# A change to a kernel

A Trainium2 kernel in Tile for eight cores. Each change is traced through the code before it is run; then its result is given, and at the end why.

## The inputs

From the reference program:

~~~python
kernel_name = 'mk_vit_tower_d1_tok_img256_r4_f01844'
~~~

The reference program's inputs, by name, type and shape, before any split over the cores:

~~~text
x: bfloat16 [128, 64, 64, 3]
L0_tok_fc0_w: bfloat16 [3, 32]
L0_tok_fc0_b: bfloat16 [32]
L0_tok_ln0_g: bfloat16 [32]
L0_tok_ln0_b: bfloat16 [32]
L0_tok_w1r: bfloat16 [4, 32, 32, 12, 12]
L0_tok_w1i: bfloat16 [4, 32, 32, 12, 12]
L0_tok_w2r: bfloat16 [4, 32, 32, 12, 12]
L0_tok_w2i: bfloat16 [4, 32, 32, 12, 12]
L0_tok_conv_w: bfloat16 [4, 32, 32]
L0_tok_conv_b: bfloat16 [4, 32]
L0_tok_ln_g: bfloat16 [4, 32]
L0_tok_ln_b: bfloat16 [4, 32]
L0_tok_fc1_w: bfloat16 [32, 128]
L0_tok_fc1_b: bfloat16 [128]
L0_tok_fc2_w: bfloat16 [128, 64]
L0_tok_fc2_b: bfloat16 [64]
L0_tok_fc3_w: bfloat16 [64, 1]
L0_tok_fc3_b: bfloat16 [1]
L0_attn_Wq: bfloat16 [64, 64]
L0_attn_bq: bfloat16 [64]
L0_attn_Wk: bfloat16 [64, 64]
L0_attn_bk: bfloat16 [64]
L0_attn_Wv: bfloat16 [64, 64]
L0_attn_bv: bfloat16 [64]
L0_attn_Wo: bfloat16 [64, 64]
L0_attn_bo: bfloat16 [64]
L0_ffn_gamma: bfloat16 [64]
L0_ffn_beta: bfloat16 [64]
L0_ffn_Wr: bfloat16 [64, 8]
L0_ffn_br: bfloat16 [8]
L0_ffn_W1: bfloat16 [8, 64, 128]
L0_ffn_b1: bfloat16 [8, 128]
L0_ffn_W2: bfloat16 [8, 128, 64]
L0_ffn_b2: bfloat16 [8, 64]
~~~

## The kernel

This version passes the check below. Parts that the changes do not touch are left out, as marked.

~~~python
import numpy as np
import concourse.bass as bass
from concourse import mybir
_N_CORES = 8
dt = mybir.dt
F16, BF, F32, I32 = dt.float16, dt.bfloat16, dt.float32, dt.int32
AF = mybir.ActivationFunctionType
ALU = mybir.AluOpType
AX = mybir.AxisListType
EPS = 1e-5
def input_shard_spec():
    return {"x": (("core_a", "core_b", "hbm"), None, None, None)}
def _consts():
    c = {}
    n = np.arange(64)
    ky = np.arange(12)
    kx = np.r_[np.arange(12), np.arange(52, 64)]
    p = np.arange(128)
    ident = np.eye(128)
    perm = np.zeros((128, 128))
    j = np.arange(128)
    perm[(j % 4) * 32 + j // 4, j] = 1.0
# ... lines 23 to 45 left out
    i2 = np.zeros((2, 64, 4, 64))
# ... lines 47 to 50 left out
    off = {}
    def put(name, a):
        nonlocal pack
        b = np.zeros((128, a.shape[1]))
        b[:a.shape[0]] = a
        off[name] = (pack.shape[1], a.shape[1])
        pack = np.concatenate([pack, b], 1)
# ... lines 58 to 67 left out
    put("cr", np.tile(np.eye(32) - 1 / 32, (1, 4)))
# ... lines 69 to 81 left out
    return c
def kernel(tc, ins, outs):
    from contextlib import ExitStack
    with ExitStack() as es:
        _body(es, tc, ins, outs)
def _body(es, tc, ins, outs):
    nc = tc.nc
    sb = lambda name, bufs=1: es.enter_context(tc.sbuf_pool(name=name, bufs=bufs))
    cons = sb("cons")
    yhp = sb("yhp")
    work = sb("work")
    psY = es.enter_context(tc.psum_pool(name="psY", bufs=2))
    psM = es.enter_context(tc.psum_pool(name="psM", bufs=3))
    psV = es.enter_context(tc.psum_pool(name="psV", bufs=1))
    drp = es.enter_context(tc.tile_pool(name="drp", bufs=1, space=bass.MemoryType.DRAM))
    act, dve, pool, pe, sp = nc.scalar, nc.vector, nc.gpsimd, nc.tensor, nc.sync
    C = _consts()
    d16 = nc.inline_tensor(C["f16"], name="kc16")
    dbf = nc.inline_tensor(C["bf"], name="kcbf")
    d32 = nc.inline_tensor(C["f32"], name="kc32")
    c16 = cons.tile(list(C["f16"].shape), F16, name="c16")
    cbf = cons.tile(list(C["bf"].shape), BF, name="cbf")
    id32 = cons.tile([128, 128], F32, name="id32")
    X = work.tile([128, 8, 192], BF, name="X", tag="P", bufs=2)
    xv = ins["x"].rearrange("(h bb tb b) y x c -> h b bb tb y (x c)", h=2, bb=2, tb=2, b=2)
    for h in range(2):
        for bb in range(2):
# ... lines 109 to 112 left out
    sp.dma_start(out=cbf[:], in_=dbf[:, :])
    sp.dma_start(out=c16[:], in_=d16[:, :])
    sp.dma_start(out=id32[:], in_=d32[:, :])
    K = lambda n: c16[:, C["off"][n][0]:C["off"][n][0] + C["off"][n][1]]
    ind = cbf[:, 388:392]
    W0t = work.tile([97, 32], BF, name="W0t")
    sp.dma_start(out=W0t[0:96, :], in_=ins["L0_tok_fc0_w"][:, :].unsqueeze(0).to_broadcast([32, 3, 32]))
    sp.dma_start(out=W0t[96:97, :], in_=ins["L0_tok_fc0_b"][:].unsqueeze(0))
    VR = work.tile([26, 128], BF, name="VR")
    def vrow(r, v, k, rep):
        sp.dma_start(out=VR[r:r + k, :].rearrange("k (r f) -> k r f", r=rep),
                     in_=v.unsqueeze(1).to_broadcast([k, rep, 128 // rep]))
# ... lines 125 to 129 left out
    vrow(11, ins["L0_ffn_b1"][:, :], 8, 1)
    vrow(19, ins["L0_tok_fc2_b"][:].unsqueeze(0), 1, 2)
    vrow(20, ins["L0_attn_bq"][:].unsqueeze(0), 1, 2)
    vrow(21, ins["L0_attn_bk"][:].unsqueeze(0), 1, 2)
    vrow(22, ins["L0_tok_conv_b"][:, :], 4, 4)
    cw4 = work.tile([32, 4, 4, 32], BF, name="cw4", tag="Bt")
    for q in range(4):
        sp.dma_start(out=cw4[:, :, q, :], in_=ins["L0_tok_conv_w"].rearrange("l o c -> o l c"))
    Wt = cons.tile([128, 2, 36, 2, 128], BF, name="Wt")
    pool.memset(Wt[:].rearrange("p a b c d -> p (a b c d)").bitcast(I32), 0)
    def load_w(l):
        raw = work.tile([128, 32, 12, 12], BF, name="raw", tag="raw")
        for s in range(2):
            for ci, nm in enumerate("ri"):
                r0 = (s * 2 + ci) * 32
                sp.dma_start(out=raw[r0:r0 + 32].rearrange("i o x y -> i (o x y)"),
                             in_=ins[f"L0_tok_w{s + 1}{nm}"][l].rearrange("i o x y -> i (o x y)"))
        Rr = work.tile([128, 4, 36, 32], BF, name="Rr", tag="Rr")
        for q in range(4):
            pool.tensor_copy(Rr[:, q].rearrange("p (a x) o -> p a x o", a=3),
                             raw[:].rearrange("p o x (a q) -> p q a x o", q=4)[:, q])
        return Rr
    def scatter_w(Rr):
        for q in range(4):
            for s in range(2):
                for ci in range(2):
                    r0 = (s * 2 + ci) * 32
                    sp.dma_start(out=Wt[q * 32:q * 32 + 32, s, :, ci, q * 32:q * 32 + 32], in_=Rr[r0:r0 + 32, q])
    Rr0 = load_w(0)
    scatter_w(Rr0)
    f1w = work.tile([128, 128], BF, name="f1w")
    for q in range(4):
        sp.dma_start(out=f1w[q * 32:q * 32 + 32, :], in_=ins["L0_tok_fc1_w"][:, :])
    f2w = cons.tile([128, 64], BF, name="f2w")
    sp.dma_start(out=f2w[:], in_=ins["L0_tok_fc2_w"][:, :])
    f3w = cons.tile([128, 2], BF, name="f3w")
    pool.memset(f3w[:], 0.0)
    for q in range(2):
        sp.dma_start(out=f3w[q * 64:q * 64 + 64, q:q + 1], in_=ins["L0_tok_fc3_w"][:, :])
    f3b = cons.tile([128, 1], BF, name="f3b")
    sp.dma_start(out=f3b[:], in_=ins["L0_tok_fc3_b"][:].unsqueeze(0).to_broadcast([128, 1]))
    BD = work.tile([128, 4, 128], BF, name="BD", tag="M")
    pool.memset(BD[:], 0.0)
    for i, nm in enumerate(("Wq", "Wk", "Wv", "Wo")):
        for t in range(2):
            sp.dma_start(out=BD[t * 64:t * 64 + 64, i, t * 64:t * 64 + 64], in_=ins["L0_attn_" + nm][:, :])
    rows = cons.tile([128, 4, 64], BF, name="rows")
    for i, nm in enumerate(("L0_attn_bv", "L0_attn_bo", "L0_ffn_gamma", "L0_ffn_beta")):
        sp.dma_start(out=rows[:, i, :], in_=ins[nm][:].unsqueeze(0).to_broadcast([128, 64]))
    brr = cons.tile([128, 8], BF, name="brr")
    sp.dma_start(out=brr[:], in_=ins["L0_ffn_br"][:].unsqueeze(0).to_broadcast([128, 8]))
    W1 = cons.tile([128, 8, 128], BF, name="W1")
    for t in range(2):
        sp.dma_start(out=W1[t * 64:t * 64 + 64], in_=ins["L0_ffn_W1"].rearrange("e d h -> d e h"))
    W2 = cons.tile([128, 8, 64], BF, name="W2")
    sp.dma_start(out=W2[:], in_=ins["L0_ffn_W2"].rearrange("e h d -> h e d"))
    b2r = cons.tile([1, 512], BF, name="b2r")
    sp.dma_start(out=b2r[:], in_=ins["L0_ffn_b2"].rearrange("e d -> (e d)").unsqueeze(0))
    WrB = work.tile([128, 16], BF, name="WrB")
    pool.memset(WrB[:], 0.0)
    for t in range(2):
        sp.dma_start(out=WrB[t * 64:t * 64 + 64, t * 8:t * 8 + 8], in_=ins["L0_ffn_Wr"][:, :])
    W0c = work.tile([97, 32], F32, name="W0c")
    mu = work.tile([97, 1], F32, name="mu")
    dve.tensor_reduce(out=mu[:], in_=W0t[:], axis=AX.X, op=ALU.add)
    dve.tensor_scalar(out=mu[:], in0=mu[:], scalar1=1 / 32, scalar2=None, op0=ALU.mult)
    dve.tensor_scalar(out=W0c[:], in0=W0t[:], scalar1=mu[:], scalar2=None, op0=ALU.subtract)
    W0e = cons.tile([97, 32, 32], F16, name="W0e")
    dve.tensor_tensor(out=W0e[:], in0=W0c[:].unsqueeze(1).to_broadcast([97, 32, 32]),
                      in1=K("w0m")[0:97].unsqueeze(2).to_broadcast([97, 32, 32]), op=ALU.mult)
    xT = cons.tile([97, 2, 8, 2, 64], BF, name="xT")
    pool.memset(xT[96:97], 1.0)
    for yh in range(2):
        for tb in range(2):
            ps = psM.tile([128, 512], F32, name="psx", tag="m")
            for c in range(3):
                o = 3 * (tb * 64 + yh * 32) + 2 - c
                pe.matmul(ps[0:96, :], lhsT=cbf[:, o:o + 96], rhs=X[:, :, c::3], start=(c == 0), stop=(c == 2))
            act.copy(out=xT[0:96, yh, :, tb, :], in_=ps[0:96, :].rearrange("p (a b) -> p a b", b=64))
    VC = cons.tile([128, 26], F32, name="VC")
    ps = psM.tile([128, 512], F32, name="psv", tag="m")
    pe.matmul(ps[:, 0:26], lhsT=VR[:], rhs=K("id")[0:26, 0:26], start=True, stop=True)
    dve.tensor_copy(VC[:], ps[:, 0:26])
    CW = cons.tile([128, 4, 128], F16, name="CW")
    ps = psM.tile([128, 512], F32, name="psc", tag="m")
    for l in range(4):
        pe.matmul(ps[:, l * 128:l * 128 + 128], lhsT=cw4[:, l].rearrange("o q c -> o (q c)"), rhs=K("cr")[0:32, :],
                  start=True, stop=True)
    dve.tensor_tensor(out=CW[:], in0=ps[:].rearrange("p (l f) -> p l f", l=4),
                      in1=K("bd").unsqueeze(1).to_broadcast([128, 4, 128]), op=ALU.mult)
    cbias = cons.tile([128, 4], F32, name="cbias")
    dve.tensor_scalar(out=cbias[:], in0=VC[:, 22:26], scalar1=8.0, scalar2=None, op0=ALU.mult)
    F1W = cons.tile([128, 128], F16, name="F1W")
    dve.tensor_scalar(out=F1W[:], in0=f1w[:], scalar1=VC[:, 5:6], scalar2=None, op0=ALU.mult)
    b3c = work.tile([32, 1], BF, name="b3c")
    dve.tensor_copy(b3c[:], VC[0:32, 9:10])
    ps = psM.tile([128, 512], F32, name="psb", tag="m")
    pe.matmul(ps[:, 0:1], lhsT=f1w[0:32, :], rhs=b3c[:], start=True, stop=True)
    f1b = cons.tile([128, 1], F32, name="f1b")
    dve.tensor_tensor(out=f1b[:], in0=ps[:, 0:1], in1=VC[:, 10:11], op=ALU.add)
    AW = cons.tile([128, 4, 128], BF, name="AW")
    idb = work.tile([128, 128], BF, name="idb")
    dve.tensor_copy(idb[:], K("id"))
    ps = psM.tile([128, 512], BF, name="psw", tag="m")
    for i in range(4):
        pe.transpose(ps[:, i * 128:i * 128 + 128], BD[:, i], idb[:])
    dve.tensor_copy(AW[:].rearrange("p a b -> p (a b)"), ps[:])
    WrF = cons.tile([128, 16], F32, name="WrF")
    dve.tensor_copy(WrF[:], WrB[:])
    one64 = cons.tile([128, 64], F32, name="one64")
    pool.memset(one64[:], 1.0)
    one1 = cons.tile([1, 128], BF, name="one1")
    pool.memset(one1[:], 1.0)
    YH = [yhp.tile([128, 8192], F16, name=f"yh{h}") for h in range(2)]
    CP = [cons.tile([96, 64, 32], F16, name=f"cp{h}") for h in range(2)]
    for h in range(2):
        pool.memset(CP[h][:, 48:64, :], 0.0)
    Hs = [None, None]
    def newton(pfx, v, shape, out):
        x = work.tile(shape, F32, name=pfx + "x", tag=pfx + "x", bufs=2)
        t = work.tile(shape, F32, name=pfx + "t", tag=pfx + "t", bufs=2)
        dve.tensor_scalar(out=t[:].bitcast(I32), in0=v.bitcast(I32), scalar1=1, scalar2=None, op0=ALU.logical_shift_right)
        dve.tensor_scalar(out=x[:].bitcast(I32), in0=t[:].bitcast(I32), scalar1=-1.0, scalar2=float(0x5F3759DF),
                          op0=ALU.mult, op1=ALU.add)
        for it in range(2):
            dve.tensor_tensor(out=t[:], in0=x[:], in1=x[:], op=ALU.mult)
            dve.scalar_tensor_tensor(out=t[:], in0=t[:], scalar=-0.5, in1=v, op0=ALU.mult, op1=ALU.mult)
            dve.scalar_tensor_tensor(out=(out if it == 1 else x[:]), in0=t[:], scalar=1.5, in1=x[:], op0=ALU.add, op1=ALU.mult)
    def y_mm(hf, l, qd, t, ps):
        if l < 0:
            for k in range(4):
                yp = t * 4 + k
                yh, ylo = yp // 8, yp % 8
                i = hf * 4 + qd * 2
                pe.matmul(ps[:, k * 256:k * 256 + 256],
                          lhsT=W0e[:, ylo * 4:ylo * 4 + 4, :].rearrange("p a b -> p (a b)"),
                          rhs=xT[:, yh, i:i + 2, :, :].rearrange("p a b c -> p (a b c)"), start=(k % 2 == 0), stop=(k % 2 == 1))
            return
        H = Hs[hf]
        for k2 in range(2):
            c0 = qd * 4096 + t * 1024 + k2 * 512
            pe.matmul(ps[:, k2 * 512:k2 * 512 + 512], lhsT=CW[:, l, :], rhs=YH[hf][:, c0:c0 + 512], start=True, stop=False)
            for k in range(2):
                yp = t * 4 + k2 * 2 + k
                r = qd * 64 + yp * 4
                pe.matmul(ps[:, k2 * 512 + k * 256:k2 * 512 + k * 256 + 256],
                          lhsT=H[:, r:r + 4, :].rearrange("p a b -> p (a b)"), rhs=K("i2"), start=False, stop=(k == 1))
    def ln_block(hf, l):
        yh = YH[hf]
        for qd in range(2):
            vp = psV.tile([128, 512], F32, name="vp", tag="v")
            for t2 in range(2):
                for t in (t2 * 2, t2 * 2 + 1):
                    ps = psY.tile([128, 1024], F32, name="psy", tag="y")
                    y_mm(hf, l, qd, t, ps)
                    c0 = qd * 4096 + t * 1024
                    act.copy(out=yh[:, c0:c0 + 1024], in_=ps[:])
                    yield
                c0 = qd * 4096 + t2 * 2048
                for t in range(2):
                    sq = work.tile([128, 1024], BF, name="sq", tag="sq", bufs=3)
                    s0 = c0 + t * 1024
                    (pool if l >= 0 and t2 * 2 + t in (1, 3) else dve).tensor_tensor(out=sq[:], in0=yh[:, s0:s0 + 1024], in1=yh[:, s0:s0 + 1024], op=ALU.mult)
                    for k in range(8):
                        ch = t2 * 16 + t * 8 + k
                        pe.matmul(vp[:, ch:128:32], lhsT=sq[:, k * 128:k * 128 + 128], rhs=ind, start=(ch == 0), stop=(ch == 31))
                    yield
            v = work.tile([128, 128], F32, name="v", tag="v", bufs=2)
            dve.tensor_scalar(out=v[:], in0=vp[:, 0:128], scalar1=EPS, scalar2=None, op0=ALU.add)
            r16 = work.tile([128, 128], F16, name="r16", tag="r16", bufs=2)
            newton("n", v[:], [128, 128], r16[:])
            pt = psV.tile([128, 1024], F16, name="prt", tag="v")
            pe.transpose(pt[:, 0:128], r16[:], K("id"))
            rT = work.tile([128, 128], F16, name="rT", tag="rT", bufs=2)
            dve.tensor_copy(rT[:], pt[:, 0:128])
            yield
            rd = drp.tile([128, 128], F16, name="rd", tag="rd", bufs=4)
            sp.dma_start(out=rd[:], in_=rT[:])
            for t2 in range(2):
                c0 = qd * 4096 + t2 * 2048
                rB = work.tile([128, 2048], F16, name="rB", tag="rB", bufs=3)
                sp.dma_start(out=rB[:], in_=rd[:].rearrange("(b c) f -> b (c f)", b=4)[:, t2 * 2048:t2 * 2048 + 2048]
                             .unsqueeze(1).to_broadcast([4, 32, 2048]))
                dve.tensor_tensor(out=yh[:, c0:c0 + 2048], in0=yh[:, c0:c0 + 2048], in1=rB[:], op=ALU.mult)
                if l < 0:
                    dve.tensor_scalar(out=yh[:, c0:c0 + 2048], in0=yh[:, c0:c0 + 2048], scalar1=VC[:, 0:1], scalar2=VC[:, 1:2],
                                      op0=ALU.mult, op1=ALU.add)
                elif l < 3:
                    act.activation(out=yh[:, c0:c0 + 2048], in_=yh[:, c0:c0 + 2048], func=AF.Gelu,
                                   scale=VC[:, 2 + l:3 + l], bias=VC[:, 6 + l:7 + l])
                yield
    def spectral(hf, l):
        yh = YH[hf]
        A = work.tile([128, 2, 48, 32], F16, name="A", tag="A")
        Bt = work.tile([128, 3, 72, 8], F16, name="Bt", tag="Bt")
        Ps = [work.tile([128, 32, 2, 64], F16, name="P", tag="P", bufs=2) for _ in range(2)]
        for bb in range(2):
            for b in range(2):
                for yb in range(2):
                    pt = psM.tile([128, 1024], F16, name="ptt", tag="m")
                    for k in range(8):
                        c0 = bb * 4096 + (yb * 8 + k) * 256 + b * 128
                        pe.transpose(pt[:, k * 128:k * 128 + 128], yh[:, c0:c0 + 128], K("perm"))
                    dve.tensor_copy(
                        Ps[bb][:, :, b, yb * 32:yb * 32 + 32].rearrange("p c (k q) -> p k c q", q=4),
                        pt[:].rearrange("p (k c q) -> p k c q", k=8, q=4))
                    yield
            for cg in range(4):
                ps = psM.tile([128, 512], F32, name="pf1", tag="m")
                for c in range(8):
                    pe.matmul(ps[:, c * 48:c * 48 + 48], lhsT=Ps[bb][:, cg * 8 + c].rearrange("p a b -> p (a b)"),
                              rhs=K("df1"), start=(c == 0), stop=(c == 7))
                dve.tensor_copy(A[:, bb, :, cg * 8:cg * 8 + 8], ps[:, 0:384].rearrange("p (c j) -> p j c", j=48))
                yield
            for tb in range(2):
                ps = psM.tile([128, 512], F32, name="pf2", tag="m")
                for a in range(3):
                    for ri, kn in enumerate(("d2r", "d2i")):
                        j0 = tb * 24 + ri * 12 + a * 4
                        pe.matmul(ps[:, a * 144:a * 144 + 144], lhsT=A[:, bb, j0:j0 + 4, :].rearrange("p a b -> p (a b)"),
                                  rhs=K(kn), start=(a == 0 and ri == 0), stop=(a == 2 and ri == 1))
                b0 = tb * 2 + bb
                act.copy(out=Bt[:, :, :, b0::4],
                         in_=ps[:, 0:432].rearrange("p (a k b) -> p a k b", a=3, b=2))
                yield
        M = work.tile([128, 3, 8, 48], F16, name="M", tag="M")
        for a in range(3):
            ps = psM.tile([128, 512], F32, name="pmx", tag="m")
            for kx in range(24):
                s, x = kx // 12, kx % 12
                bv = Bt[:, a, kx * 3:kx * 3 + 3, :].rearrange("p v b -> p (v b)")
                pe.matmul(ps[:, kx * 16:kx * 16 + 16], lhsT=Wt[:, s, a * 12 + x, 0, :], rhs=bv[:, 8:24],
                          start=(kx == 0), stop=False)
# ... lines 363 to 368 left out
        dve.tensor_scalar(out=M[0:32, 0, :, 0:1], in0=M[0:32, 0, :, 0:1], scalar1=cbias[0:32, l:l + 1], scalar2=None, op0=ALU.add)
        cp = CP[hf]
        for a in range(3):
            ps = psM.tile([128, 512], F32, name="pt2", tag="m")
            for g in range(4):
                pe.matmul(ps[0:96, g * 128:g * 128 + 128], lhsT=M[:, a, g * 2:g * 2 + 2, :].rearrange("p a b -> p (a b)"),
                          rhs=K("cmat"), start=(g == 0), stop=(g == 3))
            dve.tensor_copy(cp[:, 0:48, :].rearrange("p (g k) o -> p g k o", g=4)[:, :, a * 4:a * 4 + 4, :],
                            ps[0:96, :].rearrange("p (g k o) -> p g k o", g=4, k=4))
            yield
        H = work.tile([128, 128, 32], F16, name="H", tag=f"H{hf}")
        Hs[hf] = H
        for og in range(8):
            ps = psM.tile([128, 512], F32, name="pi1", tag="m")
            for o in range(4):
                for ri, kn in enumerate(("i1r", "i1i")):
                    pe.matmul(ps[ri * 64:ri * 64 + 64, o * 128:o * 128 + 128], lhsT=cp[:, :, og * 4 + o],
                              rhs=K(kn)[0:96, :], start=(o == 0), stop=(o == 3))
            if og % 2:
# ... lines 388 to 391 left out
    def head(hf):
        yh = YH[hf]
        hT = cons.tile([128, 2, 2, 64], F32, name=f"hT{hf}")
        for bb in range(2):
            for g in range(8):
                c0 = bb * 4096 + g * 512
                G1 = work.tile([128, 4, 512], F16, name="G1", tag=("raw", "Rr")[g % 2])
                G2 = work.tile([128, 2, 512], F16, name="G2", tag="G2", bufs=2)
                for pr in range(2):
                    ps = psY.tile([128, 1024], F32, name="pfc1", tag="y")
                    for k in range(2):
                        q = pr * 2 + k
                        pe.matmul(ps[:, k * 512:k * 512 + 512], lhsT=F1W[q * 32:q * 32 + 32, :],
                                  rhs=yh[q * 32:q * 32 + 32, c0:c0 + 512], start=True, stop=True)
                    act.activation(out=G1[:, pr * 2:pr * 2 + 2, :].rearrange("p a b -> p (a b)"), in_=ps[:], func=AF.Gelu,
                                   bias=f1b[:], scale=1.0)
                ps = psY.tile([128, 1024], F32, name="pfc2", tag="y")
                for pr in range(2):
                    for k in range(2):
                        pe.matmul(ps[k * 64:k * 64 + 64, pr * 512:pr * 512 + 512], lhsT=f2w[:], rhs=G1[:, pr * 2 + k, :],
                                  start=True, stop=True)
                act.activation(out=G2[:].rearrange("p a b -> p (a b)"), in_=ps[:], func=AF.Gelu, bias=VC[:, 19:20], scale=1.0)
                p3 = psM.tile([128, 512], F32, name="pfc3", tag="m")
                for pr in range(2):
                    for yl in range(2):
                        for b in range(2):
                            o = b * 8 + yl * 4 + pr * 2
                            s = yl * 256 + b * 128
                            pe.matmul(p3[:, o:o + 2], lhsT=G2[:, pr, s:s + 128], rhs=f3w[:], start=(pr + yl + b == 0),
# ... lines 421 to 425 left out
    def stats(pfx, xin):
        s = work.tile([128, 4], F32, name=pfx + "s", tag=pfx + "s")
        xc = work.tile([128, 4, 64], F32, name=pfx + "c", tag=pfx + "c")
        sq = work.tile([128, 4, 64], F32, name=pfx + "q", tag=pfx + "q")
        vv = work.tile([128, 4], F32, name=pfx + "v", tag=pfx + "v")
        dve.tensor_reduce(out=s[:], in_=xin, axis=AX.X, op=ALU.add)
        dve.tensor_scalar(out=s[:], in0=s[:], scalar1=1 / 64, scalar2=None, op0=ALU.mult)
        dve.tensor_tensor(out=xc[:], in0=xin, in1=s[:].unsqueeze(2).to_broadcast([128, 4, 64]), op=ALU.subtract)
        dve.tensor_tensor(out=sq[:], in0=xc[:], in1=xc[:], op=ALU.mult)
        dve.tensor_reduce(out=vv[:], in_=sq[:], axis=AX.X, op=ALU.add)
        dve.tensor_scalar(out=vv[:], in0=vv[:], scalar1=1 / 64, scalar2=None, op0=ALU.mult)
        return xc, vv
    bc = lambda a, n=64: a.unsqueeze(2).to_broadcast([128, 4, n])
    row = lambda i: rows[:, i, :].unsqueeze(1).to_broadcast([128, 4, 64])
    def tail(hf, hT):
        wt = lambda shape, dty, nm: work.tile(shape, dty, name=nm, tag="t" + nm)
        xr = wt([128, 4, 64], F32, "xr")
        ps = psM.tile([128, 512], F32, name="pa0", tag="m")
        for bb in range(2):
            pe.transpose(ps[:, bb * 128:bb * 128 + 128], hT[:, bb].rearrange("p a b -> p (a b)"), id32[:])
        dve.tensor_copy(xr[:].rearrange("p a b -> p (a b)"), ps[:, 0:256])
# ... lines 447 to 449 left out
        newton("m", vv[:], [128, 4], rr[:])
        xn = wt([128, 4, 64], F16, "xn")
        dve.tensor_tensor(out=xn[:], in0=xc[:], in1=bc(rr[:]), op=ALU.mult)
        pt = psM.tile([128, 1024], F16, name="pa1", tag="m")
        for bb in range(2):
            pe.transpose(pt[:, bb * 128:bb * 128 + 128], xn[:, bb * 2:bb * 2 + 2, :].rearrange("p a b -> p (a b)"), K("id"))
        xnT = wt([128, 256], F16, "xnT")
        dve.tensor_copy(xnT[:], pt[:, 0:256])
        yield
        QT = wt([128, 256], F32, "QT")
        KT = wt([128, 256], F32, "KT")
        ps = psM.tile([128, 512], F32, name="pa2", tag="m")
        for i in range(2):
            pe.matmul(ps[:, i * 256:i * 256 + 256], lhsT=AW[:, i], rhs=xnT[:], start=(i == 0), stop=(i == 1))
        dve.tensor_scalar(out=QT[:], in0=ps[:, 0:256], scalar1=VC[:, 20:21], scalar2=None, op0=ALU.add)
        dve.tensor_scalar(out=KT[:], in0=ps[:, 256:512], scalar1=VC[:, 21:22], scalar2=None, op0=ALU.add)
        Q2 = work.tile([128, 256], F32, name="Q2", tag="l1q")
# ... lines 467 to 472 left out
        S = work.tile([128, 4, 64], F32, name="S", tag="l1c")
        for tb in range(2):
            r = slice(tb * 64, tb * 64 + 64)
            pv = psM.tile([128, 512], F32, name="pav", tag="m")
            pS = psM.tile([128, 512], F32, name="pas", tag="m")
            for g in range(4):
                pe.matmul(pv[r, g * 64:g * 64 + 64], lhsT=xnT[r, g * 64:g * 64 + 64], rhs=AW[r, 2, tb * 64:tb * 64 + 64],
                          start=(g == 0), stop=(g == 3))
                bb, b = g // 2, g % 2
# ... lines 482 to 498 left out
        dve.reciprocal(out=sm[:], in_=sm[:])
        yield
        Pn = wt([128, 4, 64], F16, "Pn")
        dve.tensor_tensor(out=Pn[:], in0=S[:], in1=bc(sm[:]), op=ALU.mult)
        pt = psM.tile([128, 1024], F16, name="pa3", tag="m")
        for bb in range(2):
            pe.transpose(pt[:, bb * 128:bb * 128 + 128], Pn[:, bb * 2:bb * 2 + 2, :].rearrange("p a b -> p (a b)"), K("id"))
        PT = wt([128, 256], F16, "PT")
        dve.tensor_copy(PT[:], pt[:, 0:256])
        aT = wt([128, 256], F16, "aT")
        for tb in range(2):
            r = slice(tb * 64, tb * 64 + 64)
            pa = psM.tile([128, 512], F32, name="pa4", tag="m")
            for g in range(4):
                cs = slice(g * 64, g * 64 + 64)
                pe.matmul(pa[r, cs], lhsT=V2[r, g, :], rhs=PT[r, cs], start=(g == 0), stop=(g == 3))
            dve.tensor_copy(aT[r, :], pa[r, 0:256])
        ps = psM.tile([128, 512], F32, name="pa5", tag="m")
        for bb in range(2):
            pe.matmul(ps[:, bb * 128:bb * 128 + 128], lhsT=aT[:, bb * 128:bb * 128 + 128], rhs=AW[:, 3], start=(bb == 0),
                      stop=(bb == 1))
        yield
        h2 = work.tile([128, 4, 64], F32, name="h2", tag="tQm")
# ... lines 522 to 536 left out
        un = work.tile([128, 4, 64], F32, name="un", tag="tQT")
        dve.tensor_tensor(out=un[:], in0=xc[:], in1=bc(r2[:]), op=ALU.mult)
        dve.tensor_tensor(out=un[:], in0=un[:], in1=row(2), op=ALU.mult)
        dve.tensor_tensor(out=un[:], in0=un[:], in1=row(3), op=ALU.add)
        ps = psM.tile([128, 512], F32, name="pm0", tag="m")
        for bb in range(2):
            pe.transpose(ps[:, bb * 128:bb * 128 + 128], un[:, bb * 2:bb * 2 + 2, :].rearrange("p a b -> p (a b)"), id32[:])
        uT = work.tile([128, 256], F32, name="uT", tag="tKT")
        u16 = wt([128, 256], F16, "u16")
        dve.tensor_copy(uT[:], ps[:, 0:256])
        act.copy(out=u16[:], in_=uT[:])
        ps = psM.tile([128, 512], F32, name="pm1", tag="m")
        for bb in range(2):
            pe.matmul(ps[:, bb * 16:bb * 16 + 16], lhsT=uT[:, bb * 128:bb * 128 + 128], rhs=WrF[:], start=(bb == 0), stop=(bb == 1))
        yield
        lg = wt([128, 4, 8], F32, "lg")
        dve.tensor_tensor(out=lg[:], in0=ps[:, 0:32].rearrange("p (a b) -> p a b", a=4),
                          in1=brr[:].unsqueeze(1).to_broadcast([128, 4, 8]), op=ALU.add)
        m1 = wt([128, 4], F32, "m1")
# ... lines 556 to 570 left out
        he = work.tile([128, 8, 2, 256], F16, name="he", tag=f"H{hf}")
        for e in range(8):
            for tb in range(2):
                r = slice(tb * 64, tb * 64 + 64)
                ps = psM.tile([128, 512], F32, name="pm2", tag="m")
                pe.matmul(ps[:, 0:256], lhsT=W1[r, e, :], rhs=u16[r, :], start=True, stop=True)
                act.activation(out=he[:, e, tb], in_=ps[:, 0:256], func=AF.Gelu, bias=VC[:, 11 + e:12 + e], scale=1.0)
            yield
        yield
        ob = wt([128, 4, 64], BF, "ob")
        for bb in range(2):
            for tb in range(2):
                ps = psM.tile([128, 512], F32, name="pm3", tag="m")
                pe.matmul(ps[:], lhsT=one1[:], rhs=b2r[:], start=True, stop=False)
                for e in range(8):
                    pe.matmul(ps[:, e * 64:e * 64 + 64], lhsT=he[:, e, tb, bb * 128:bb * 128 + 128], rhs=W2[:, e, :], start=False,
                              stop=(e == 7))
                gi = bb * 2 + tb
                ty = work.tile([128, 8, 64], F32, name="ty", tag="ty", bufs=1)
                dve.tensor_tensor(out=ty[:], in0=ps[:].rearrange("p (e d) -> p e d", e=8),
                                  in1=sel[:, gi, :].unsqueeze(2).to_broadcast([128, 8, 64]), op=ALU.mult)
                tr = work.tile([128, 64], F32, name="tr", tag="tr", bufs=2)
                dve.tensor_reduce(out=tr[:], in_=ty[:].rearrange("p e d -> p d e"), axis=AX.X, op=ALU.add)
                dve.tensor_tensor(out=ob[:, gi, :], in0=tr[:], in1=h2[:, gi, :], op=ALU.add)
        every = cons.tile([128, 8, 256], BF, name=f"every{hf}")
# ... lines 596 to 605 left out
    hTs = [None, None]
    def merge(*gens):
        gens = [[g, n, 0.0] for g, n in gens]
        while gens:
            gens.sort(key=lambda t: t[2] / t[1])
            try:
                next(gens[0][0])
                gens[0][2] += 1
            except StopIteration:
                gens.pop(0)
    LN, SP, HD = 30, 36, 16
    merge((ln_block(0, -1), LN))
    merge((spectral(0, 0), SP), (ln_block(1, -1), LN))
    for l in range(4):
        if l < 3:
# ... lines 621 to 629 left out
~~~

## The check

Each version is built for the chip and then run in the instruction-level simulator with its race detector on. The run must end, and the outputs must be finite and agree with the reference within bounds. A version can fail by a data race, a semaphore race, a deadlock, NaN or inf, wrong values, a read of memory that it has not written, or a refusal by the build. The simulator fills memory that was never written with NaN and refuses most reads of bytes that still belong to an earlier tile. Tile gives a tile its slot at its first write; tiles of one tag take their slots in the order in which the code first writes them, while other ready work may be reordered; a deadlock over slots is found when the kernel is built.

## Change 1, to the kernel above

~~~diff
--- before.py
+++ after.py
@@ -90,8 +90,8 @@
     cons = sb("cons")
     yhp = sb("yhp")
     work = sb("work")
-    psY = es.enter_context(tc.psum_pool(name="psY", bufs=2))
-    psM = es.enter_context(tc.psum_pool(name="psM", bufs=3))
+    psY = es.enter_context(tc.psum_pool(name="psY", bufs=3))
+    psM = es.enter_context(tc.psum_pool(name="psM", bufs=2))
     psV = es.enter_context(tc.psum_pool(name="psV", bufs=1))
     drp = es.enter_context(tc.tile_pool(name="drp", bufs=1, space=bass.MemoryType.DRAM))
     act, dve, pool, pe, sp = nc.scalar, nc.vector, nc.gpsimd, nc.tensor, nc.sync
@@ -132,22 +132,25 @@
     vrow(20, ins["L0_attn_bq"][:].unsqueeze(0), 1, 2)
     vrow(21, ins["L0_attn_bk"][:].unsqueeze(0), 1, 2)
     vrow(22, ins["L0_tok_conv_b"][:, :], 4, 4)
-    cw4 = work.tile([32, 4, 4, 32], BF, name="cw4", tag="Bt")
+    cw4 = work.tile([32, 4, 4, 32], BF, name="cw4", tag="Bt", bufs=2)
     for q in range(4):
         sp.dma_start(out=cw4[:, :, q, :], in_=ins["L0_tok_conv_w"].rearrange("l o c -> o l c"))
     Wt = cons.tile([128, 2, 36, 2, 128], BF, name="Wt")
     pool.memset(Wt[:].rearrange("p a b c d -> p (a b c d)").bitcast(I32), 0)
     def load_w(l):
-        raw = work.tile([128, 32, 12, 12], BF, name="raw", tag="raw")
-        for s in range(2):
-            for ci, nm in enumerate("ri"):
-                r0 = (s * 2 + ci) * 32
-                sp.dma_start(out=raw[r0:r0 + 32].rearrange("i o x y -> i (o x y)"),
-                             in_=ins[f"L0_tok_w{s + 1}{nm}"][l].rearrange("i o x y -> i (o x y)"))
-        Rr = work.tile([128, 4, 36, 32], BF, name="Rr", tag="Rr")
-        for q in range(4):
-            pool.tensor_copy(Rr[:, q].rearrange("p (a x) o -> p a x o", a=3),
-                             raw[:].rearrange("p o x (a q) -> p q a x o", q=4)[:, q])
+        out = []
+        for oh in range(2):
+            raw = work.tile([128, 16, 12, 12], BF, name="raw", tag="raw")
+            for s in range(2):
+                for ci, nm in enumerate("ri"):
+                    r0 = (s * 2 + ci) * 32
+                    sp.dma_start(out=raw[r0:r0 + 32].rearrange("i o x y -> i (o x y)"),
+                                 in_=ins[f"L0_tok_w{s + 1}{nm}"][l, :, oh * 16:oh * 16 + 16].rearrange("i o x y -> i (o x y)"))
+            if oh == 0:
+                Rr = work.tile([128, 4, 36, 32], BF, name="Rr", tag="Rr")
+            for q in range(4):
+                pool.tensor_copy(Rr[:, q, :, oh * 16:oh * 16 + 16].rearrange("p (a x) o -> p a x o", a=3),
+                                 raw[:].rearrange("p o x (a q) -> p q a x o", q=4)[:, q])
         return Rr
     def scatter_w(Rr):
         for q in range(4):
@@ -168,7 +171,7 @@
         sp.dma_start(out=f3w[q * 64:q * 64 + 64, q:q + 1], in_=ins["L0_tok_fc3_w"][:, :])
     f3b = cons.tile([128, 1], BF, name="f3b")
     sp.dma_start(out=f3b[:], in_=ins["L0_tok_fc3_b"][:].unsqueeze(0).to_broadcast([128, 1]))
-    BD = work.tile([128, 4, 128], BF, name="BD", tag="M")
+    BD = work.tile([128, 4, 128], BF, name="BD", tag="M", bufs=2)
     pool.memset(BD[:], 0.0)
     for i, nm in enumerate(("Wq", "Wk", "Wv", "Wo")):
         for t in range(2):
@@ -201,17 +204,17 @@
     pool.memset(xT[96:97], 1.0)
     for yh in range(2):
         for tb in range(2):
-            ps = psM.tile([128, 512], F32, name="psx", tag="m")
+            ps = psM.tile([128, 512], F32, name="psx", tag="m0")
             for c in range(3):
                 o = 3 * (tb * 64 + yh * 32) + 2 - c
                 pe.matmul(ps[0:96, :], lhsT=cbf[:, o:o + 96], rhs=X[:, :, c::3], start=(c == 0), stop=(c == 2))
             act.copy(out=xT[0:96, yh, :, tb, :], in_=ps[0:96, :].rearrange("p (a b) -> p a b", b=64))
     VC = cons.tile([128, 26], F32, name="VC")
-    ps = psM.tile([128, 512], F32, name="psv", tag="m")
+    ps = psM.tile([128, 512], F32, name="psv", tag="m1")
     pe.matmul(ps[:, 0:26], lhsT=VR[:], rhs=K("id")[0:26, 0:26], start=True, stop=True)
     dve.tensor_copy(VC[:], ps[:, 0:26])
     CW = cons.tile([128, 4, 128], F16, name="CW")
-    ps = psM.tile([128, 512], F32, name="psc", tag="m")
+    ps = psM.tile([128, 512], F32, name="psc", tag="m1")
     for l in range(4):
         pe.matmul(ps[:, l * 128:l * 128 + 128], lhsT=cw4[:, l].rearrange("o q c -> o (q c)"), rhs=K("cr")[0:32, :],
                   start=True, stop=True)
@@ -223,14 +226,14 @@
     dve.tensor_scalar(out=F1W[:], in0=f1w[:], scalar1=VC[:, 5:6], scalar2=None, op0=ALU.mult)
     b3c = work.tile([32, 1], BF, name="b3c")
     dve.tensor_copy(b3c[:], VC[0:32, 9:10])
-    ps = psM.tile([128, 512], F32, name="psb", tag="m")
+    ps = psM.tile([128, 512], F32, name="psb", tag="m1")
     pe.matmul(ps[:, 0:1], lhsT=f1w[0:32, :], rhs=b3c[:], start=True, stop=True)
     f1b = cons.tile([128, 1], F32, name="f1b")
     dve.tensor_tensor(out=f1b[:], in0=ps[:, 0:1], in1=VC[:, 10:11], op=ALU.add)
     AW = cons.tile([128, 4, 128], BF, name="AW")
     idb = work.tile([128, 128], BF, name="idb")
     dve.tensor_copy(idb[:], K("id"))
-    ps = psM.tile([128, 512], BF, name="psw", tag="m")
+    ps = psM.tile([128, 512], BF, name="psw", tag="m1")
     for i in range(4):
         pe.transpose(ps[:, i * 128:i * 128 + 128], BD[:, i], idb[:])
     dve.tensor_copy(AW[:].rearrange("p a b -> p (a b)"), ps[:])
@@ -255,36 +258,33 @@
             dve.tensor_tensor(out=t[:], in0=x[:], in1=x[:], op=ALU.mult)
             dve.scalar_tensor_tensor(out=t[:], in0=t[:], scalar=-0.5, in1=v, op0=ALU.mult, op1=ALU.mult)
             dve.scalar_tensor_tensor(out=(out if it == 1 else x[:]), in0=t[:], scalar=1.5, in1=x[:], op0=ALU.add, op1=ALU.mult)
-    def y_mm(hf, l, qd, t, ps):
-        if l < 0:
-            for k in range(4):
-                yp = t * 4 + k
-                yh, ylo = yp // 8, yp % 8
+    def y_mm(hf, l, qd, t, k2, ps):
+        H = Hs[hf]
+        if l >= 0:
+            c0 = qd * 4096 + t * 1024 + k2 * 512
+            pe.matmul(ps[:], lhsT=CW[:, l, :], rhs=YH[hf][:, c0:c0 + 512], start=True, stop=False)
+        for k in range(2):
+            yp = t * 4 + k2 * 2 + k
+            o = ps[:, k * 256:k * 256 + 256]
+            if l < 0:
                 i = hf * 4 + qd * 2
-                pe.matmul(ps[:, k * 256:k * 256 + 256],
-                          lhsT=W0e[:, ylo * 4:ylo * 4 + 4, :].rearrange("p a b -> p (a b)"),
-                          rhs=xT[:, yh, i:i + 2, :, :].rearrange("p a b c -> p (a b c)"), start=(k % 2 == 0), stop=(k % 2 == 1))
-            return
-        H = Hs[hf]
-        for k2 in range(2):
-            c0 = qd * 4096 + t * 1024 + k2 * 512
-            pe.matmul(ps[:, k2 * 512:k2 * 512 + 512], lhsT=CW[:, l, :], rhs=YH[hf][:, c0:c0 + 512], start=True, stop=False)
-            for k in range(2):
-                yp = t * 4 + k2 * 2 + k
+                pe.matmul(o, lhsT=W0e[:, yp % 8 * 4:yp % 8 * 4 + 4, :].rearrange("p a b -> p (a b)"),
+                          rhs=xT[:, yp // 8, i:i + 2, :, :].rearrange("p a b c -> p (a b c)"), start=(k == 0), stop=(k == 1))
+            else:
                 r = qd * 64 + yp * 4
-                pe.matmul(ps[:, k2 * 512 + k * 256:k2 * 512 + k * 256 + 256],
-                          lhsT=H[:, r:r + 4, :].rearrange("p a b -> p (a b)"), rhs=K("i2"), start=False, stop=(k == 1))
+                pe.matmul(o, lhsT=H[:, r:r + 4, :].rearrange("p a b -> p (a b)"), rhs=K("i2"), start=False, stop=(k == 1))
     def ln_block(hf, l):
         yh = YH[hf]
         for qd in range(2):
             vp = psV.tile([128, 512], F32, name="vp", tag="v")
             for t2 in range(2):
                 for t in (t2 * 2, t2 * 2 + 1):
-                    ps = psY.tile([128, 1024], F32, name="psy", tag="y")
-                    y_mm(hf, l, qd, t, ps)
-                    c0 = qd * 4096 + t * 1024
-                    act.copy(out=yh[:, c0:c0 + 1024], in_=ps[:])
-                    yield
+                    for k2 in range(2):
+                        ps = psY.tile([128, 512], F32, name="psy", tag="y")
+                        y_mm(hf, l, qd, t, k2, ps)
+                        c0 = qd * 4096 + t * 1024 + k2 * 512
+                        act.copy(out=yh[:, c0:c0 + 512], in_=ps[:])
+                        yield
                 c0 = qd * 4096 + t2 * 2048
                 for t in range(2):
                     sq = work.tile([128, 1024], BF, name="sq", tag="sq", bufs=3)
@@ -320,13 +320,12 @@
                 yield
     def spectral(hf, l):
         yh = YH[hf]
-        A = work.tile([128, 2, 48, 32], F16, name="A", tag="A")
-        Bt = work.tile([128, 3, 72, 8], F16, name="Bt", tag="Bt")
+        Bt = work.tile([128, 3, 72, 8], F16, name="Bt", tag="Bt", bufs=2)
         Ps = [work.tile([128, 32, 2, 64], F16, name="P", tag="P", bufs=2) for _ in range(2)]
         for bb in range(2):
             for b in range(2):
                 for yb in range(2):
-                    pt = psM.tile([128, 1024], F16, name="ptt", tag="m")
+                    pt = psM.tile([128, 1024], F16, name="ptt", tag=f"m{hf}")
                     for k in range(8):
                         c0 = bb * 4096 + (yb * 8 + k) * 256 + b * 128
                         pe.transpose(pt[:, k * 128:k * 128 + 128], yh[:, c0:c0 + 128], K("perm"))
@@ -334,27 +333,28 @@
                         Ps[bb][:, :, b, yb * 32:yb * 32 + 32].rearrange("p c (k q) -> p k c q", q=4),
                         pt[:].rearrange("p (k c q) -> p k c q", k=8, q=4))
                     yield
+            A = work.tile([128, 48, 32], F16, name="A", tag="A", bufs=3)
             for cg in range(4):
-                ps = psM.tile([128, 512], F32, name="pf1", tag="m")
+                ps = psM.tile([128, 512], F32, name="pf1", tag=f"m{hf}")
                 for c in range(8):
                     pe.matmul(ps[:, c * 48:c * 48 + 48], lhsT=Ps[bb][:, cg * 8 + c].rearrange("p a b -> p (a b)"),
                               rhs=K("df1"), start=(c == 0), stop=(c == 7))
-                dve.tensor_copy(A[:, bb, :, cg * 8:cg * 8 + 8], ps[:, 0:384].rearrange("p (c j) -> p j c", j=48))
+                dve.tensor_copy(A[:, :, cg * 8:cg * 8 + 8], ps[:, 0:384].rearrange("p (c j) -> p j c", j=48))
                 yield
             for tb in range(2):
-                ps = psM.tile([128, 512], F32, name="pf2", tag="m")
+                ps = psM.tile([128, 512], F32, name="pf2", tag=f"m{hf}")
                 for a in range(3):
                     for ri, kn in enumerate(("d2r", "d2i")):
                         j0 = tb * 24 + ri * 12 + a * 4
-                        pe.matmul(ps[:, a * 144:a * 144 + 144], lhsT=A[:, bb, j0:j0 + 4, :].rearrange("p a b -> p (a b)"),
+                        pe.matmul(ps[:, a * 144:a * 144 + 144], lhsT=A[:, j0:j0 + 4, :].rearrange("p a b -> p (a b)"),
                                   rhs=K(kn), start=(a == 0 and ri == 0), stop=(a == 2 and ri == 1))
                 b0 = tb * 2 + bb
                 act.copy(out=Bt[:, :, :, b0::4],
                          in_=ps[:, 0:432].rearrange("p (a k b) -> p a k b", a=3, b=2))
                 yield
-        M = work.tile([128, 3, 8, 48], F16, name="M", tag="M")
+        M = work.tile([128, 3, 8, 48], F16, name="M", tag="M", bufs=2)
         for a in range(3):
-            ps = psM.tile([128, 512], F32, name="pmx", tag="m")
+            ps = psM.tile([128, 512], F32, name="pmx", tag=f"m{hf}")
             for kx in range(24):
                 s, x = kx // 12, kx % 12
                 bv = Bt[:, a, kx * 3:kx * 3 + 3, :].rearrange("p v b -> p (v b)")
@@ -369,7 +369,7 @@
         dve.tensor_scalar(out=M[0:32, 0, :, 0:1], in0=M[0:32, 0, :, 0:1], scalar1=cbias[0:32, l:l + 1], scalar2=None, op0=ALU.add)
         cp = CP[hf]
         for a in range(3):
-            ps = psM.tile([128, 512], F32, name="pt2", tag="m")
+            ps = psM.tile([128, 512], F32, name="pt2", tag=f"m{hf}")
             for g in range(4):
                 pe.matmul(ps[0:96, g * 128:g * 128 + 128], lhsT=M[:, a, g * 2:g * 2 + 2, :].rearrange("p a b -> p (a b)"),
                           rhs=K("cmat"), start=(g == 0), stop=(g == 3))
@@ -379,7 +379,7 @@
         H = work.tile([128, 128, 32], F16, name="H", tag=f"H{hf}")
         Hs[hf] = H
         for og in range(8):
-            ps = psM.tile([128, 512], F32, name="pi1", tag="m")
+            ps = psM.tile([128, 512], F32, name="pi1", tag=f"m{hf}")
             for o in range(4):
                 for ri, kn in enumerate(("i1r", "i1i")):
                     pe.matmul(ps[ri * 64:ri * 64 + 64, o * 128:o * 128 + 128], lhsT=cp[:, :, og * 4 + o],
@@ -397,21 +397,17 @@
                 c0 = bb * 4096 + g * 512
                 G1 = work.tile([128, 4, 512], F16, name="G1", tag=("raw", "Rr")[g % 2])
                 G2 = work.tile([128, 2, 512], F16, name="G2", tag="G2", bufs=2)
+                for q in range(4):
+                    ps = psY.tile([128, 512], F32, name="pfc1", tag="y")
+                    pe.matmul(ps[:], lhsT=F1W[q * 32:q * 32 + 32, :], rhs=yh[q * 32:q * 32 + 32, c0:c0 + 512],
+                              start=True, stop=True)
+                    act.activation(out=G1[:, q, :], in_=ps[:], func=AF.Gelu, bias=f1b[:], scale=1.0)
                 for pr in range(2):
-                    ps = psY.tile([128, 1024], F32, name="pfc1", tag="y")
+                    ps = psY.tile([128, 512], F32, name="pfc2", tag="y")
                     for k in range(2):
-                        q = pr * 2 + k
-                        pe.matmul(ps[:, k * 512:k * 512 + 512], lhsT=F1W[q * 32:q * 32 + 32, :],
-                                  rhs=yh[q * 32:q * 32 + 32, c0:c0 + 512], start=True, stop=True)
-                    act.activation(out=G1[:, pr * 2:pr * 2 + 2, :].rearrange("p a b -> p (a b)"), in_=ps[:], func=AF.Gelu,
-                                   bias=f1b[:], scale=1.0)
-                ps = psY.tile([128, 1024], F32, name="pfc2", tag="y")
-                for pr in range(2):
-                    for k in range(2):
-                        pe.matmul(ps[k * 64:k * 64 + 64, pr * 512:pr * 512 + 512], lhsT=f2w[:], rhs=G1[:, pr * 2 + k, :],
-                                  start=True, stop=True)
-                act.activation(out=G2[:].rearrange("p a b -> p (a b)"), in_=ps[:], func=AF.Gelu, bias=VC[:, 19:20], scale=1.0)
-                p3 = psM.tile([128, 512], F32, name="pfc3", tag="m")
+                        pe.matmul(ps[k * 64:k * 64 + 64, :], lhsT=f2w[:], rhs=G1[:, pr * 2 + k, :], start=True, stop=True)
+                    act.activation(out=G2[:, pr, :], in_=ps[:], func=AF.Gelu, bias=VC[:, 19:20], scale=1.0)
+                p3 = psM.tile([128, 512], F32, name="pfc3", tag=f"m{hf}")
                 for pr in range(2):
                     for yl in range(2):
                         for b in range(2):
@@ -440,7 +436,7 @@
     def tail(hf, hT):
         wt = lambda shape, dty, nm: work.tile(shape, dty, name=nm, tag="t" + nm)
         xr = wt([128, 4, 64], F32, "xr")
-        ps = psM.tile([128, 512], F32, name="pa0", tag="m")
+        ps = psM.tile([128, 512], F32, name="pa0", tag=f"m{hf}")
         for bb in range(2):
             pe.transpose(ps[:, bb * 128:bb * 128 + 128], hT[:, bb].rearrange("p a b -> p (a b)"), id32[:])
         dve.tensor_copy(xr[:].rearrange("p a b -> p (a b)"), ps[:, 0:256])
@@ -450,7 +446,7 @@
         newton("m", vv[:], [128, 4], rr[:])
         xn = wt([128, 4, 64], F16, "xn")
         dve.tensor_tensor(out=xn[:], in0=xc[:], in1=bc(rr[:]), op=ALU.mult)
-        pt = psM.tile([128, 1024], F16, name="pa1", tag="m")
+        pt = psM.tile([128, 1024], F16, name="pa1", tag=f"m{hf}")
         for bb in range(2):
             pe.transpose(pt[:, bb * 128:bb * 128 + 128], xn[:, bb * 2:bb * 2 + 2, :].rearrange("p a b -> p (a b)"), K("id"))
         xnT = wt([128, 256], F16, "xnT")
@@ -458,7 +454,7 @@
         yield
         QT = wt([128, 256], F32, "QT")
         KT = wt([128, 256], F32, "KT")
-        ps = psM.tile([128, 512], F32, name="pa2", tag="m")
+        ps = psM.tile([128, 512], F32, name="pa2", tag=f"m{hf}")
         for i in range(2):
             pe.matmul(ps[:, i * 256:i * 256 + 256], lhsT=AW[:, i], rhs=xnT[:], start=(i == 0), stop=(i == 1))
         dve.tensor_scalar(out=QT[:], in0=ps[:, 0:256], scalar1=VC[:, 20:21], scalar2=None, op0=ALU.add)
@@ -473,8 +469,8 @@
         S = work.tile([128, 4, 64], F32, name="S", tag="l1c")
         for tb in range(2):
             r = slice(tb * 64, tb * 64 + 64)
-            pv = psM.tile([128, 512], F32, name="pav", tag="m")
-            pS = psM.tile([128, 512], F32, name="pas", tag="m")
+            pv = psM.tile([128, 512], F32, name="pav", tag=f"m{hf}")
+            pS = psM.tile([128, 512], F32, name="pas", tag=f"m{hf}")
             for g in range(4):
                 pe.matmul(pv[r, g * 64:g * 64 + 64], lhsT=xnT[r, g * 64:g * 64 + 64], rhs=AW[r, 2, tb * 64:tb * 64 + 64],
                           start=(g == 0), stop=(g == 3))
@@ -500,7 +496,7 @@
         yield
         Pn = wt([128, 4, 64], F16, "Pn")
         dve.tensor_tensor(out=Pn[:], in0=S[:], in1=bc(sm[:]), op=ALU.mult)
-        pt = psM.tile([128, 1024], F16, name="pa3", tag="m")
+        pt = psM.tile([128, 1024], F16, name="pa3", tag=f"m{hf}")
         for bb in range(2):
             pe.transpose(pt[:, bb * 128:bb * 128 + 128], Pn[:, bb * 2:bb * 2 + 2, :].rearrange("p a b -> p (a b)"), K("id"))
         PT = wt([128, 256], F16, "PT")
@@ -508,12 +504,12 @@
         aT = wt([128, 256], F16, "aT")
         for tb in range(2):
             r = slice(tb * 64, tb * 64 + 64)
-            pa = psM.tile([128, 512], F32, name="pa4", tag="m")
+            pa = psM.tile([128, 512], F32, name="pa4", tag=f"m{hf}")
             for g in range(4):
                 cs = slice(g * 64, g * 64 + 64)
                 pe.matmul(pa[r, cs], lhsT=V2[r, g, :], rhs=PT[r, cs], start=(g == 0), stop=(g == 3))
             dve.tensor_copy(aT[r, :], pa[r, 0:256])
-        ps = psM.tile([128, 512], F32, name="pa5", tag="m")
+        ps = psM.tile([128, 512], F32, name="pa5", tag=f"m{hf}")
         for bb in range(2):
             pe.matmul(ps[:, bb * 128:bb * 128 + 128], lhsT=aT[:, bb * 128:bb * 128 + 128], rhs=AW[:, 3], start=(bb == 0),
                       stop=(bb == 1))
@@ -538,14 +534,14 @@
         dve.tensor_tensor(out=un[:], in0=xc[:], in1=bc(r2[:]), op=ALU.mult)
         dve.tensor_tensor(out=un[:], in0=un[:], in1=row(2), op=ALU.mult)
         dve.tensor_tensor(out=un[:], in0=un[:], in1=row(3), op=ALU.add)
-        ps = psM.tile([128, 512], F32, name="pm0", tag="m")
+        ps = psM.tile([128, 512], F32, name="pm0", tag=f"m{hf}")
         for bb in range(2):
             pe.transpose(ps[:, bb * 128:bb * 128 + 128], un[:, bb * 2:bb * 2 + 2, :].rearrange("p a b -> p (a b)"), id32[:])
         uT = work.tile([128, 256], F32, name="uT", tag="tKT")
         u16 = wt([128, 256], F16, "u16")
         dve.tensor_copy(uT[:], ps[:, 0:256])
         act.copy(out=u16[:], in_=uT[:])
-        ps = psM.tile([128, 512], F32, name="pm1", tag="m")
+        ps = psM.tile([128, 512], F32, name="pm1", tag=f"m{hf}")
         for bb in range(2):
             pe.matmul(ps[:, bb * 16:bb * 16 + 16], lhsT=uT[:, bb * 128:bb * 128 + 128], rhs=WrF[:], start=(bb == 0), stop=(bb == 1))
         yield
@@ -572,7 +568,7 @@
         for e in range(8):
             for tb in range(2):
                 r = slice(tb * 64, tb * 64 + 64)
-                ps = psM.tile([128, 512], F32, name="pm2", tag="m")
+                ps = psM.tile([128, 512], F32, name="pm2", tag=f"m{hf}")
                 pe.matmul(ps[:, 0:256], lhsT=W1[r, e, :], rhs=u16[r, :], start=True, stop=True)
                 act.activation(out=he[:, e, tb], in_=ps[:, 0:256], func=AF.Gelu, bias=VC[:, 11 + e:12 + e], scale=1.0)
             yield
@@ -580,7 +576,7 @@
         ob = wt([128, 4, 64], BF, "ob")
         for bb in range(2):
             for tb in range(2):
-                ps = psM.tile([128, 512], F32, name="pm3", tag="m")
+                ps = psM.tile([128, 512], F32, name="pm3", tag=f"m{hf}")
                 pe.matmul(ps[:], lhsT=one1[:], rhs=b2r[:], start=True, stop=False)
                 for e in range(8):
                     pe.matmul(ps[:, e * 64:e * 64 + 64], lhsT=he[:, e, tb, bb * 128:bb * 128 + 128], rhs=W2[:, e, :], start=False,
@@ -613,7 +609,7 @@
                 gens[0][2] += 1
             except StopIteration:
                 gens.pop(0)
-    LN, SP, HD = 30, 36, 16
+    LN, SP, HD = 38, 36, 16
     merge((ln_block(0, -1), LN))
     merge((spectral(0, 0), SP), (ln_block(1, -1), LN))
     for l in range(4):
~~~

### Trace

1. The hunks in order.
   - Pools: `psY` bufs 2→3, `psM` bufs 3→2, `psV` unchanged at 1.
   - `cw4`: tag "Bt" gains bufs=2.
   - `load_w`: `raw` becomes [128,16,12,12], allocated twice per call under tag "raw"; `Rr` is allocated at `oh == 0` and written in halves of `o`.
   - `BD`: tag "M" gains bufs=2.
   - Setup PSUM tiles: `psx` takes tag "m0"; `psv`, `psc`, `psb`, `psw` take "m1".
   - `y_mm` and `ln_block`: one [128,512] tile per k2, with one copy and one yield each.
   - `spectral`: `A` is per bb, [128,48,32], bufs=3; `Bt` and `M` have bufs=2; PSUM tags become `m{hf}`.
   - `head`: pfc1 per q and pfc2 per pr, in [128,512] tiles; pfc3 under `m{hf}`.
   - `tail`: every `m` becomes `m{hf}`; `LN` 30→38.

2. PSUM space. Before: psY 2 × 4096 B = 4 banks, psM 3, psV 1, so 8. After: psY 3 × 2048 B = 3 banks; psM has tags m0 and m1 with 2 slots each, so 4; psV 1. The total is 8 of the 8 banks of 2 KiB that the Trainium skill gives each partition. A leftover tag "m" in an omitted line would add 2 banks. The omitted lines 363–368, 388–391, 421–425, 447–449, 467–472, 482–498, 522–536, 556–570 and 596–605 are outside the hunks, and the diff's line numbers agree with them being unchanged. Whether one holds a `tag="m"` cannot be seen; the retagging covers every printed one.

3. SBUF growth per partition, by tag.
   - "raw": was 32·144·2 = 9216 B. Now `raw` is 4608 B, and `G1` under "raw" is 4·512·2 = 4096 B, so the maximum is 4608: −4608.
   - "Rr": 4·36·32·2 = 9216 B, unchanged.
   - "A": was 2·48·32·2 = 6144 B ×1; now 3072 B ×3 = 9216 B: +3072.
   - "Bt": 3·72·8·2 = 3456 B, second slot: +3456.
   - "M": 3·8·48·2 = 2304 B, second slot: +2304.
   
   The net is +4224 B. Printed totals: Wt 36864, YH 2×16384 = 32768, CP 2×4096 = 8192, P 2×8192 = 16384, H 2×8192 = 16384, rB 3×4096 = 12288, sq 3×2048 = 6144, xT 4096, W0e 2048, G2 2×2048 = 4096. That is 139264. Add raw, Rr, A, Bt, M at 4608+9216+9216+6912+4608 = 34560, giving 173824. The rest: W1 2048, W2 1024, b2r 1024, rows 512, AW 1024, CW 1024, id32 512, one64 256, hT 2×1024, every 2×4096, small weights about 1.5 KB, v/r16/rT 2048, newton n 2×2×512 = 2048, ty 2048, and the tail and stats tiles at roughly 1 KB each for some fifteen. That reaches about 212000 B. The usable space is near 208 KiB = 212992 B.

4. This nears the limit, but `c16` and `cbf` have widths from `_consts`, which is partly left out, and the omitted tail tiles are also unknown. `cbf` has at least 392 columns, 784 B; `c16` holds id, perm, df1, d2r, d2i, cmat, i1r, i1i, i2, bd, cr, w0m, several KB. Tail tiles by print: xr 1024, xn 512, xnT 512, QT 1024, KT 1024, Pn 512, PT 512, aT 512, u16 512, lg 128, ob 512, l1c 1024, l1q 1024, Qm and V2 unseen. The `every` tile is [128,8,256] BF = 4096 B each. The sum cannot be formed exactly, so the space question remains open, with a margin that may be either sign.

5. Are the two `raw` halves ordered? The tag has one slot. The second tile's first DMA waits for release of the first, whose readers are the four `pool.tensor_copy` of oh = 0. Those precede it in code and depend on the four DMAs of oh = 0 and on the `Rr` slot. `Rr` is first written by oh = 0's copies. For a later `load_w`, the previous `Rr` is released after its `scatter_w`; the call sites at 621–629 are left out. If a new load comes before the old scatter, `Rr` already had to pass through the single slot before the change. The new dependence adds SP DMAs of oh = 1 waiting on pool copies, which wait on the old `Rr` release. Its scatter DMAs read the old `Rr` and write `Wt` and need nothing of the new load, so no cycle is added.

6. Shapes in `load_w`: the source `[l, :, oh*16:oh*16+16]` is i, 16, 12, 12, and 16·144 = 2304 elements match `raw`. `(o x y)` merges since o, x, y stay contiguous; i keeps stride 4608. The copy: `Rr[:, q, :, oh*16:...]` is [128,36,16], viewed p,3,12,16; the input view is q-indexed p,a,x,16. Shapes agree, all 32 columns are written, and `return Rr` sees the name bound at oh = 0. `out = []` is unused.

7. `y_mm` for l<0: t=0,k2=0 gives yp 0,1; k2=1 gives 2,3; t=3,k2=1 gives 14,15, so xT index 1 and ylo 6,7. The old k=0..3 with start at k%2==0 paired the same columns per bank. `H = Hs[hf]` may be None here, but it is unused on that branch. For l≥0 the CW matmul has start=True across the bank and the two H matmuls accumulate, the last with stop. The read of YH at c0 to c0+512 precedes the copy onto the same columns, and the copy depends on the matmul through `ps`.

8. Does a squared chunk read before the copies? Four copies cover c0..c0+2048 before the `sq` loop, and dependencies track bytes. Yields per qd: 2·(4+2)+1+2 = 15 before, so 30. Now 2·(4+2) has the 2 copies become 4: 2·(4+2)=12, +1+2 = 15, and before it was 2·(2+2)+3 = 11, total 22. The old constant 30 was thus a weight, not a count; the new total is 30 against 38, also 8 over. It only sets merge ratio.

9. Can slots deadlock? `A` per bb is written by four copies, then read by six matmuls per tb; two are live per spectral, 3 slots serve in code order. `Ps` has 2 slots under tag "P" shared with `X`: unchanged. `Bt` allocated at top is first written in pf2. Its bufs=2 matches `cw4`, and `M` matches `BD`, so no tag has conflicting bufs.

10. `pav` and `pas` in `tail` are live together: 2 tiles of `m{hf}`, and the tag has exactly 2 slots. At tb = 1 a new pv waits for tb = 0's release. Omitted lines 482–498 read them; a third `m` tile there would previously have fit in 3 slots, but the diff retags none in that range. While head(hf) or spectral of the same hf runs, its tiles use the same tag, yet each such tile is evacuated in its own stretch before a yield. The `pm0`→`pm1` sequence: `pm1` is live over a yield, alone.

11. `head`: pfc1 q writes G1[:, q], four tiles through 3 slots, each freed by its Gelu. pfc2 pr writes partitions k·64, then G2[:, pr] from all 128. All halves are filled before pfc3 reads G2. `F1W[q*32...]` as row tile q writes distinct psY tiles, so two that are live together have distinct banks; by the Trainium skill different row tiles may not access one PSUM bank at the same time.

12. Setup tags: psv, psc, psb, psw pass through 2 slots of m1, each evacuated by a printed DVE op. psw in BF is 1 KiB, padded to the bank.

13. Weighing: data flow, slots and banks close. The riskiest new access is `pS` beside `pv` in two slots, closed by the two-slot tag and its per-hf split. What remains open is the SBUF total, which the net +4224 B could push over; the shrink of `raw` suggests the space was budgeted. The forecast is a pass, with a build refusal for space as the main alternative.

Verdict before the run: it passes the check (chance of passing: 73 in 100).

### Result

The version was refused by the build.

~~~text
ValueError: Not enough space for pool "work" with 107.09375 kb per partition, max_allocated=0 in MemoryType.SB. There was 103.875 kb per partition left
Pool allocated at kernel.py:104
~~~

## Trying a fix

The message says pool "work" needs 107.09375 kb, 109664 B, per partition, with 103.875 kb, 106368 B, left: 3296 B too much. The pool takes its tags' largest tiles times their slots. The change moves `raw` from 9216 to 4608 B, but "A" from 6144 to 3 × 3072 B, "Bt" from 3456 to 6912 B and "M" from 2304 to 4608 B, a net growth of 4224 B. Without it the pool needs 105440 B and fits by 928 B. Step 3 had this growth and step 4 left the total open. A repair must free 3296 B. A third `A` slot frees only 3072 B and the second `M` slot 2304 B. The second "Bt" slot, set at `cw4` and `Bt`, frees 3456 B alone; the passing kernel runs with one.

~~~diff
--- before.py
+++ after.py
@@ -133,5 +133,5 @@
     vrow(21, ins["L0_attn_bk"][:].unsqueeze(0), 1, 2)
     vrow(22, ins["L0_tok_conv_b"][:, :], 4, 4)
-    cw4 = work.tile([32, 4, 4, 32], BF, name="cw4", tag="Bt", bufs=2)
+    cw4 = work.tile([32, 4, 4, 32], BF, name="cw4", tag="Bt")
     for q in range(4):
         sp.dma_start(out=cw4[:, :, q, :], in_=ins["L0_tok_conv_w"].rearrange("l o c -> o l c"))
@@ -321,5 +321,5 @@
     def spectral(hf, l):
         yh = YH[hf]
-        Bt = work.tile([128, 3, 72, 8], F16, name="Bt", tag="Bt", bufs=2)
+        Bt = work.tile([128, 3, 72, 8], F16, name="Bt", tag="Bt")
         Ps = [work.tile([128, 32, 2, 64], F16, name="P", tag="P", bufs=2) for _ in range(2)]
         for bb in range(2):
~~~

The pool falls to 109664 − 3456 = 106208 B, which leaves 160 B. `cw4` is last read by the `CW` matmuls before any `Bt` is written, and each `Bt` ends with the `pmx` matmuls, so one slot serves spectral calls that do not overlap, as before the change. The new weight in `merge` comes from `LN` alone. The remaining risks are a fault hidden by the refusal: a left-out psM tile under "m", or a two-slot deadlock in `tail`. Chance of passing: 82 in 100.

The patched version passed the check.

The run confirms that freeing 3456 B in `work` is enough. It does not show that two "Bt" slots were useful, and the patched version was not run on a chip. The patch cures the fault and gives up any overlap of two `Bt` tiles. "each `Bt` ends with the `pmx` matmuls" and the non-overlapping spectral calls were guesses at left-out lines.

## Why change 1 failed

A pool must fit in the bytes per partition that the pools allocated before it leave free, and each tag counts its largest tile once for every slot. `cons` and `yhp` come before `work`, and the change alters no printed tile of theirs. Before the change, the one slot each of "A", "Bt" and "M" kept `work` inside that room, even with the larger `raw`.

On a chip. The build refuses this version, so no program exists and nothing reaches a chip.

The trace in hindsight. Steps 3, 4 and 13 went wrong. Step 3 got the +4224 B right, but "That reaches about 212000 B" does not follow: its own listed items add to roughly 214500 B, above the 212992 it names, before `c16` and `cbf`.

Step 4 then says "The sum cannot be formed exactly" and stops. A lower bound was enough. The uses fix the constants' widths: the printed `K(...)` names need 1520 columns of `c16` (3040 B), and `cbf` at least 784 B. With these, the printed `cons` and `yhp` tiles take about 106448 B and the printed `work` tags, with "l1" stats and "tQm" counted once, at least about 107600 B. Together they are about 214100 B, already over 208 KiB.

Step 13 closed the doubt with "the shrink of `raw` suggests the space was budgeted", which is a guess at intent.

Step 8's first count, 15 yields per `qd` before the change, is also false; the step itself corrects it to 11, and nothing in the result turns on it.

The patched version passes with the retagged PSUM tiles and the halved `raw` in place, so the run bears out steps 2 and 5 on banks and order.

To carry over. When a change adds slots to tags in a pool that is already nearly full, add up a lower bound from every printed tile, taking hidden constant widths from the shapes of their uses, and compare it with the space left. A shrunken tile beside the added slots is no evidence that the total fits.
